# A change to a kernel

A Trainium2 kernel in Tile for eight cores. Each change is traced through the code before it is run; then its result is given, and at the end why.

## The inputs

From the reference program:

~~~python
kernel_name = 'mk_adaln_ffn_d1_seqx_r4_ca6032'
~~~

The reference program's inputs, by name, type and shape, before any split over the cores:

~~~text
x: bfloat16 [8, 512, 256]
cond_256: bfloat16 [8, 64]
L0_cond_q_right: bfloat16 [4, 64]
L0_cond_spectral_gate: bfloat16 [1, 1, 1, 64]
L0_ffn_W_in: bfloat16 [256, 256]
L0_ffn_b_in: bfloat16 [256]
L0_ffn_W_gate: bfloat16 [256, 8]
L0_ffn_b_gate: bfloat16 [8]
L0_ffn_W1: bfloat16 [8, 256, 1024]
L0_ffn_b1: bfloat16 [8, 1024]
L0_ffn_W2: bfloat16 [8, 1024, 256]
L0_ffn_b2: bfloat16 [8, 256]
L0_ffn_W_out: bfloat16 [256, 256]
L0_ffn_b_out: bfloat16 [256]
~~~

## The kernel

This version passes the check below.

~~~python
import concourse.bass as bass
import concourse.tile as tile
from concourse import mybir
from concourse.kernels.custom_comms.operand import DstId, remote_transfer
from concourse.libnrt import PhysicalAddress, get_dma_mask_from_physical, logical_to_physical_core_id
BF = mybir.dt.bfloat16
F16 = mybir.dt.float16
F32 = mybir.dt.float32
I32 = mybir.dt.int32
ALU = mybir.AluOpType
ACT = mybir.ActivationFunctionType
AX = mybir.AxisListType
NG = 8
CAP = 512
NROT = 4
LSEL = [(0, 0, 5, 4, 1), (1, 4, 10, 2, 1), (1, 1, 10, 2, -1), (2, 7, 1, 2, 1), (2, 2, 11, 2, -1), (3, 9, 3, 2, 1), (3, 3, 3, 2, -1)]
RSEL = [(0, 0, 5, 4, 1), (1, 1, 13, 2, 1), (1, 4, 7, 2, -1), (2, 2, 5, 2, 1), (2, 8, 5, 2, -1), (3, 3, 6, 2, 1), (3, 6, 6, 2, -1)]
def input_shard_spec():
    return {"x": (("core_a", "core_b", "hbm"), None, None)}
def kernel(tc, ins, outs):
    nc = tc.nc
    out = outs[0]
    ins = {k: v[:] for k, v in ins.items()}
    x = ins["x"]
    V, S, G, PE, SP = nc.vector, nc.scalar, nc.gpsimd, nc.tensor, nc.sync
    with (
        tc.sbuf_pool(name="const", bufs=1) as cp,
    ):
        with tc.manual_schedule():
            r13 = cp.tile([13, 64], BF, name="r13")
            x_sb = cp.tile([128, 4, 256], BF, name="x_sb")
            win = cp.tile([128, 2, 256], BF, name="win")
            wgate = cp.tile([128, 2, 8], BF, name="wgate")
            rows = cp.tile([1, 264], BF, name="rows")
            bout = cp.tile([1, 256], BF, name="bout")
            b1 = cp.tile([8, 1024], BF, name="b1")
            b2 = cp.tile([8, 256], BF, name="b2")
            wout = cp.tile([128, 2, 256], BF, name="wout")
            half = cp.tile([128, 2], F32, name="half")
            V.memset(half[:], -0.5)
            warm = cp.tile([128, 1], F32, name="warm")
            SP.dma_start(out=r13[0:8], in_=ins["cond_256"])
            S.dma_start(out=r13[8:12], in_=ins["L0_cond_q_right"])
            SP.dma_start(out=win[:], in_=ins["L0_ffn_W_in"].rearrange("(k p) c -> p k c", p=128))
            S.dma_start(out=r13[12:13], in_=ins["L0_cond_spectral_gate"].rearrange("a b c d -> (a b c) d"))
            SP.dma_start(out=x_sb[:], in_=x[0].rearrange("(i p) d -> p i d", p=128))
            S.activation(warm[:], half[:, 0:1], ACT.Exp)
            S.dma_start(out=wgate[:], in_=ins["L0_ffn_W_gate"].rearrange("(k p) c -> p k c", p=128))
            SP.dma_start(out=rows[:, 0:256], in_=ins["L0_ffn_b_in"].unsqueeze(0))
            SP.dma_start(out=rows[:, 256:264], in_=ins["L0_ffn_b_gate"].unsqueeze(0))
            SP.dma_start(out=b1[:], in_=ins["L0_ffn_b1"])
            S.dma_start(out=b2[:], in_=ins["L0_ffn_b2"])
            S.dma_start(out=bout[:], in_=ins["L0_ffn_b_out"].unsqueeze(0))
            every = [cp.tile([128, 7, 256], BF, name=f"every{i}") for i in range(4)]
            yo = [cp.tile([128, 256], BF, name=f"yo{i}") for i in range(4)]
            xb = cp.tile([128, 4, 256], F32, name="xb")
            W1 = cp.tile([128, 8 * 2048], BF, name="w1")
            W2 = cp.tile([128, 8 * 2048], BF, name="w2")
            ident = cp.tile([128, 128], BF, name="ident")
            V.memset(ident[:], 0.0)
            G.affine_select(out=ident[:], in_=ident[:], pattern=[[-1, 128]], compare_op=ALU.not_equal, fill=1.0, base=0, channel_multiplier=1)
            ones = cp.tile([128, 128], BF, name="ones")
            V.memset(ones[:], 1.0)
            sm = cp.tile([13, 45], BF, name="sm")
            V.memset(sm[:], 0.0)
            for base, row0, table in ((16, 8, RSEL), (0, 0, LSEL)):
                for k, st, step, n, sign in table:
                    v = sm[:, base + st : base + st + step * (n - 1) + 1 : step]
                    V.tensor_scalar_mul(v, ident[0:13, row0 + k : row0 + k + 1].to_broadcast([13, n]), float(sign))
            V.tensor_copy(sm[:, 33:45], ident[0:13, 0:12])
            V.tensor_copy(sm[:, 32:33], ident[0:13, 12:13])
            identd = cp.tile([128, 64], BF, name="identd")
            V.tensor_add(identd[:], ident[:, 0:64], ident[:, 64:128])
            tri = cp.tile([128, 128], BF, name="tri")
            G.affine_select(out=tri[:], in_=ones[:], pattern=[[1, 128]], compare_op=ALU.is_gt, fill=0.0, base=0, channel_multiplier=-1)
            rc = cp.tile([128, 4, 152], BF, name="rc")
            ra = rc[:, :, 0:24].rearrange("p i (e c) -> p i e c", c=3)
            G.memset(rc[:, :, 24:], 0.0)
            G.iota(ra[:, :, :, 0], pattern=[[128, 4], [0, 8]], base=0, channel_multiplier=0, allow_small_or_imprecise_dtypes=True)
            G.iota(ra[:, :, :, 1], pattern=[[0, 4], [0, 8]], base=0, channel_multiplier=1, allow_small_or_imprecise_dtypes=True)
            id2 = cp.tile([3, 2], BF, name="id2")
            V.tensor_add(id2[:, 0:1], ident[0:3, 0:1], ident[0:3, 1:2])
            V.tensor_copy(id2[:, 1:2], ident[0:3, 2:3])
            t_sb = cp.tile([128, 4, 256], BF, name="t_sb")
            bias = cp.tile([128, 336], F32, name="bias")
            bcol = bias[:, 0:80].rearrange("p (t e) -> p t e", e=8)
            rr = [cp.tile([3, CAP], BF, name=f"rr{q}") for q in range(4)]
            for q in range(4):
                V.memset(rr[q][:], 0.0)
            weff = cp.tile([128, 2, 256], BF, name="weff")
            with tc.psum_pool(name="ps", bufs=1) as pp:
                def ps(shape, dt, tag):
                    return pp.tile(shape, dt, name=tag, tag=tag)
                def warm_up(tag, n):
                    to = ps([128, 512], F32, tag)
                    for _ in range(n):
                        PE.matmul(to[:], lhsT=ones[:], rhs=ones[:].unsqueeze(1).to_broadcast([128, 4, 128]), start=True, stop=True)
                warm_up("c1", 6)
                pq = ps([128, 61], F32, "b0")
                for h in range(2):
                    o = pq[64 * h : 64 * h + 64]
                    PE.matmul(o[:, 0:8], lhsT=r13[:], rhs=sm[:, 16:32].rearrange("p (k j h) -> p h k j", h=2, j=2)[:, h], start=True, stop=True)
                    PE.matmul(o[:, 8:24], lhsT=r13[:], rhs=sm[:, 0:16], start=True, stop=True)
                    PE.matmul(o[:, 24:37], lhsT=r13[:], rhs=sm[:, 32:45], start=True, stop=True)
                    PE.matmul(o[:, 37:45], lhsT=r13[:], rhs=sm[:, 0:16].rearrange("p (k h j) -> p h k j", h=2, j=4)[:, h], start=True, stop=True)
                    PE.matmul(o[:, 45:61], lhsT=r13[:], rhs=sm[:, 16:32], start=True, stop=True)
                cf = cp.tile([128, 61], F32, name="cf")
                V.tensor_copy(cf[:], pq[:])
                sq = cp.tile([128, 12], F32, name="sq")
                ss = cp.tile([128, 2], F32, name="ss")
                V.tensor_mul(sq[:], cf[:, 25:37], cf[:, 25:37])
                prod = cp.tile([128, 2, 2, 4, 4], F32, name="prod")
                V.tensor_mul(
                    prod[:, 0],
                    cf[:, 8:24].rearrange("p (i k) -> p i k", k=4).unsqueeze(1).to_broadcast([128, 2, 4, 4]),
                    cf[:, 0:8].rearrange("p (k j) -> p j k", j=2).unsqueeze(2).to_broadcast([128, 2, 4, 4]),
                )
                V.reduce_sum(ss[:, 0:1], sq[:, 0:8], axis=AX.X)
                V.reduce_sum(ss[:, 1:2], sq[:, 8:12], axis=AX.X)
                V.tensor_mul(
                    prod[:, 1],
                    cf[:, 37:45].rearrange("p (i k) -> p i k", k=4).unsqueeze(2).to_broadcast([128, 2, 4, 4]),
                    cf[:, 45:61].rearrange("p (k j) -> p j k", j=4).unsqueeze(1).to_broadcast([128, 2, 4, 4]),
                )
                V.tensor_scalar_add(ss[:], ss[:], 1e-8)
                rs = cp.tile([128, 2], F32, name="rs")
                G.tensor_tensor(out=rs[:], in0=ss[:], in1=half[:], op=ALU.pow)
                ios = cp.tile([128, 1024], F16, name="ios")
                G.iota(ios[:], pattern=[[1, 1024]], base=1, channel_multiplier=0, allow_small_or_imprecise_dtypes=True)
                G.dma_start(out=wout[:], in_=ins["L0_ffn_W_out"].rearrange("(k p) c -> p k c", p=128))
                iot = cp.tile([128, 512], F16, name="iot")
                G.iota(iot[:], pattern=[[1, 512]], base=0, channel_multiplier=0, allow_small_or_imprecise_dtypes=True)
                ee = [cp.tile([128, 2, CAP], BF, name=f"ee{q}") for q in range(2)]
                for q in range(2):
                    G.memset(ee[q][:], 0.0)
                A = cp.tile([128, 16], F32, name="A")
                V.reduce_sum(A[:], prod[:].rearrange("p a b c k -> p (a b c) k"), axis=AX.X)
                winT = cp.tile([128, 2, 256], BF, name="winT")
                pt = ps([128, 512], BF, "b1")
                for c in range(2):
                    for k in range(2):
                        PE.transpose(pt[:, 256 * c + 128 * k : 256 * c + 128 * k + 128], win[:, k, 128 * c : 128 * c + 128], ident[:])
                S.copy(winT[:].rearrange("p a b -> p (a b)"), pt[:])
                xT = cp.tile([128, 2, 512], BF, name="xT")
                def transpose_x(k):
                    pt = ps([128, 512], BF, f"a{k}")
                    for i in range(4):
                        PE.transpose(pt[:, 128 * i : 128 * i + 128], x_sb[:, i, 128 * k : 128 * k + 128], ident[:])
                    return pt
                pt2 = [None] * 3
                def start_t(q, tag, n):
                    pt2[q] = ps([128, n, 256], F32, tag)
                    PE.matmul(pt2[q][:], lhsT=ones[0:1, :], rhs=rows[:, 0:256].unsqueeze(1).to_broadcast([1, n, 256]), start=True, stop=False)
                pt = transpose_x(0)
                V.tensor_copy(xT[:, 0, :], pt[:])
                start_t(1, "d1", 1)
                scl = cp.tile([128, 1], F32, name="scl")
                V.scalar_tensor_tensor(out=scl[:], in0=rs[:, 0:1], scalar=rs[:, 1:2], in1=cf[:, 24:25], op0=ALU.mult, op1=ALU.mult)
                AA = cp.tile([128, 16], F32, name="AA")
                V.tensor_scalar_mul(AA[:], A[:], scl[:])
                pg = ps([128, 4, 8], F32, "c0")
                for h in range(2):
                    for j in range(4):
                        for c in range(2):
                            PE.matmul(pg[64 * h : 64 * h + 64, j, :], lhsT=winT[:, c, 64 * j : 64 * j + 64], rhs=wgate[:, c, :], start=(c == 0), stop=(c == 1))
                wg1 = cp.tile([128, 4, 8], F32, name="wg1")
                S.copy(wg1[:], pg[:])
                pt = transpose_x(1)
                S.copy(xT[:, 1, :], pt[:])
                pbi = ps([128, 2, 128], F32, "b1")
                for c in range(2):
                    PE.matmul(pbi[:, c, :], lhsT=rows[:, 128 * c : 128 * c + 128], rhs=ones[0:1, :], start=True, stop=True)
                binc = cp.tile([128, 2, 128], BF, name="binc")
                S.copy(binc[:], pbi[:])
                start_t(0, "a0", 2)
                lg = ps([128, 4, 8], F32, "b0")
                PE.matmul(lg[:], lhsT=ones[0:1, :], rhs=rows[:, 256:264].unsqueeze(1).to_broadcast([1, 4, 8]), start=True, stop=False)
                pd = ps([128, 336], F32, "d0")
                PE.matmul(pd[:, 80:336], lhsT=ones[0:1, :], rhs=bout[:], start=True, stop=True)
                for t in range(10):
                    src = b1[:, 128 * t : 128 * t + 128] if t < 8 else b2[:, 128 * t - 1024 : 128 * t - 896]
                    PE.matmul(pd[:, 8 * t : 8 * t + 8], lhsT=src, rhs=ident[0:8, 0:8], start=True, stop=True)
                warm_up("c1", 3)
                prw = cp.tile([128, 2, 8, 4], F32, name="prw")
                V.tensor_mul(
                    prw[:],
                    AA[:, 0:8].rearrange("p (k j) -> p k j", j=4).unsqueeze(2).to_broadcast([128, 2, 8, 4]),
                    wg1[:].rearrange("p j e -> p e j").unsqueeze(1).to_broadcast([128, 2, 8, 4]),
                )
                wlf = cp.tile([128, 2, 8], F32, name="wlf")
                wl = cp.tile([128, 2, 2, 8], BF, name="wl")
                with nc.allow_low_precision("the second term holds what the first one's rounding leaves"):
                    V.reduce_sum(wl[:, 0], prw[:], axis=AX.X)
                V.reduce_sum(wlf[:], prw[:], axis=AX.X)
                V.tensor_sub(wl[:, 1], wlf[:], wl[:, 0])
                Tb = cp.tile([128, 8, 64], BF, name="Tb")
                for n in range(8):
                    if n in (1, 4, 7):
                        S.mul(Tb[:, n, :], identd[:], AA[:, 8 + n : 9 + n])
                    else:
                        V.tensor_scalar_mul(Tb[:, n, :], identd[:], AA[:, 8 + n : 9 + n])
                S.copy(bias[:], pd[:])
                Tbv = Tb[:].rearrange("p (k j) d -> p k (j d)", k=2)
                for i in range(4):
                    for k in range(2):
                        for q in range(2):
                            PE.matmul(lg[:, i, :], lhsT=xT[:, k, 128 * i : 128 * i + 128], rhs=wl[:, q, k, :], start=False, stop=False)
                for c in range(2):
                    PE.matmul(lg[:], lhsT=binc[:, c, :], rhs=wgate[:, c, :].unsqueeze(1).to_broadcast([128, 4, 8]), start=False, stop=(c == 1))
                pw = ps([128, 2, 256], F32, "c0")
                for j in range(2):
                    for k in range(2):
                        PE.matmul(pw[:, j, :], lhsT=Tbv[:, k, 128 * j : 128 * j + 128], rhs=win[:, k, :], start=(k == 0), stop=(k == 1))
                srt = cp.tile([128, 4, 8], F32, name="srt")
                for i in range(4):
                    V.max(out=srt[:, i, :], in_=lg[:, i, :])
                mask = cp.tile([128, 4, 8], BF, name="mask")
                V.tensor_tensor(mask[:], lg[:], srt[:, :, 1:2].to_broadcast([128, 4, 8]), op=ALU.is_ge)
                dl = cp.tile([128, 4, 8], F32, name="dl")
                V.tensor_sub(dl[:], lg[:], srt[:, :, 0:1].to_broadcast([128, 4, 8]))
                ex = cp.tile([128, 4, 8], F32, name="ex")
                S.copy(weff[:], pw[:])
                S.activation(ex[:], dl[:], ACT.Exp)
                G.tensor_mul(ra[:, :, :, 2], ex[:], mask[:])
                se = [cp.tile([128, 4, CAP], BF, name=f"se{q}") for q in range(3)]
                def shapes(eng, counts=None):
                    name = eng.engine.name
                    regs = [eng.alloc_register(f"n{e}_{name}") for e in range(8)]
                    one = eng.alloc_register(f"one_{name}")
                    eng.reg_mov(one, 1)
                    for c in range(0, 8 if counts is None else 32, 8):
                        eng.reg_load(regs, (icnt if counts is None else counts)[0:1, c : c + 8])
                        for q in range(0, 8, 4):
                            to = [eng.shape_register(c + q + e) for e in range(4)]
                            eng.move_shape(to, [[(one, regs[q + e]), (one, one), (one, one), (one, one)] for e in range(4)])
                            yield from to
                def make_s(e, parts=range(4)):
                    for i in parts:
                        ii = V.tensor_scalar(
                            out=se[e % 3][:, i, :].shape_from_register(rd[e]), in0=ios[:, 0:CAP].shape_from_register(rd[e]),
                            scalar1=sl[:, i, e : e + 1], scalar2=None, op0=ALU.is_equal,
                        )
                    return ii
                warm_up("b1", 1)
                pc = ps([128, 4, 8], F32, "c1")
                for i in range(4):
                    PE.matmul(pc[:, i:4, :], lhsT=ones[:], rhs=mask[:, i : i + 1, :].to_broadcast([128, 4 - i, 8]), start=(i == 0), stop=(i == 3))
                sl_ps = ps([128, 4, 8], F32, "b1")
                PE.matmul(sl_ps[:], lhsT=tri[:], rhs=mask[:], start=True, stop=False)
                for j in range(3):
                    PE.matmul(sl_ps[:, j + 1 : 4, :], lhsT=ones[:], rhs=mask[:, j : j + 1, :].to_broadcast([128, 3 - j, 8]), start=False, stop=False)
                PE.matmul(sl_ps[:].rearrange("p i e -> p (i e)"), lhsT=ones[0:1, :], rhs=ones[0:1, 0:32], start=False, stop=True)
                icnt = cp.tile([1, 8], I32, name="icnt")
                V.tensor_scalar_max(icnt[:], pc[0:1, 3, :], 1.0)
                icut = cp.tile([1, 8, 4], I32, name="icut")
                V.tensor_scalar_max(icut[:], pc[0:1].rearrange("p i e -> p e i"), 1.0)
                sl = cp.tile([128, 4, 8], F32, name="sl")
                V.tensor_mul(sl[:], sl_ps[:], mask[:])
                rd_ = shapes(V)
                rd = [next(rd_) for _ in range(4)]
                make_s(0)
                ra_ = list(shapes(S))
                start_t(2, "a1", 1)
                for i in range(4):
                    o = pt2[i // 2 + i // 3][:, i % 2 if i < 2 else 0, :]
                    for k in range(2):
                        PE.matmul(o, lhsT=xT[:, k, 128 * i : 128 * i + 128], rhs=weff[:, k, :], start=False, stop=(i > 0 and k == 1))
                S.copy(t_sb[:, 0:2, :], pt2[0][:])
                V.tensor_copy(t_sb[:, 2, :], pt2[1][:, 0, :])
                S.copy(t_sb[:, 3, :], pt2[2][:, 0, :])
                rd += list(rd_)
                G.tensor_add(xb[:], x_sb[:], bias[:, 80:336].unsqueeze(1).to_broadcast([128, 4, 256]))
                warm_up("c0", 1)
                rp_ = shapes(PE, icut[:].rearrange("p e i -> p (e i)"))
                rp = [next(rp_) for _ in range(8)]
                cnt = cp.tile([128, 8], F32, name="cnt")
                incl = cp.tile([128, 8], F32, name="incl")
                base = cp.tile([128, 8], F32, name="base")
                ibase = cp.tile([1, 8], I32, name="ibase")
                V.tensor_copy(cnt[:], pc[:, 3, :])
                short = cp.tile([1, 8, 8], F32, name="short")
                nshort = cp.tile([1, 8], F32, name="nshort")
                ineed = cp.tile([1, 8], I32, name="ineed")
                den = cp.tile([128, 4], F32, name="den")
        tk = cp.tile([3, 1024 + CAP], BF, name="tk")
        xs = [cp.tile([128, 2, CAP], BF, name=f"xs{q}") for q in range(2)]
        mids = [cp.tile([128, 8, CAP], BF, name=f"mid{q}") for q in range(2)]
        eo = cp.tile([128, 2, 1024 + CAP], BF, name="eo")
        Pm = [cp.tile([128, 512], BF, name=f"P{g}") for g in range(NG)]
        ys = [cp.tile([128, 256], BF, name=f"y{g}") for g in range(NG)]
        tkw = cp.tile([128, NG, 2], F32, name="tkw")
        names = [f"sW{j}" for j in range(16)] + ["sS", "sA", "sD", "sE", "sF", "sG", "pR", "pE", "sK", "sP", "pC", "sO", "sC"]
        sem = {n: tc.alloc_semaphore(n) for n in names}
        with tc.psum_pool(name="ffn", bufs=1) as fp:
            rot = [fp.tile([128, 512], F32, name=f"rot{q}") for q in range(NROT)]
            pe2 = [[fp.tile([128, 512], F32, name=f"pe{q}{h}") for h in range(2)] for q in range(2)]
            po = [pe2[i // 2][i % 2][:, 0:256] for i in range(4)]
            prog, uses = [], []
            def use(kind, a, t, eng):
                prog.append(("use", len(uses)))
                uses.append((kind, a, t, eng))
            for h in range(2):
                use("X", 0, h, "AD"[h])
            for e in range(8):
                for t in range(8):
                    use("M", e, t, "D" if t % 2 and (t < 7 or e > 5) else "A")
                    if t == 2 and e < 7:
                        for h in range(2):
                            use("X", e + 1, h, "A")
                    if t == 4 and e < 7:
                        use("R", e + 1, 0, "D")
                    if (e, t) == (0, 1):
                        use("R", 0, 0, "D")
                    k = 8 * e + t
                    if 4 <= k < 63:
                        prog.append(("W", (k - 4) // 8, (k - 4) % 8))
                    if k == 62:
                        prog.append(("W", 7, 3))
                    if k == 55:
                        use("T", 0, 0, "D")
            for t in range(4, 8):
                prog.append(("W", 7, t))
            for g in range(NG):
                use("Y", g, 0, "D" if g % 2 else "A")
            for i in range(4):
                prog.append(("C", i))
            nth = {"A": 0, "D": 0}
            order = []
            for kind, a, t, eng in uses:
                nth[eng] += 1
                order.append((eng, nth[eng]))
            at = {u[:3]: i for i, u in enumerate(uses)}
            done = {
                (sem["sO"], 4): [xb, W1, W2, eo, *xs, *mids, *rot, *pe2[0], *pe2[1], *se, tk, *rr, id2, ios, iot, sl, rc, bias, icut, ibase, ineed, den, cnt, base, incl, short, nshort, t_sb, wout, *ys, *Pm, tkw, *ee],
            }
            for i in range(4):
                done.setdefault((sem["sO"], i + 1), []).append(yo[i])
            with tc.tile_critical(name="ffn", done=done):
                for e in range(8):
                    q = slice(2048 * e, 2048 * e + 2048)
                    SP.dma_start(out=W1[:, q].rearrange("p (k c) -> p k c", k=2), in_=ins["L0_ffn_W1"][e].rearrange("(k p) c -> p k c", p=128)).then_inc(sem[f"sW{2 * e}"], 16)
                    SP.dma_start(out=W2[:, q].rearrange("p (k c) -> p k c", k=8), in_=ins["L0_ffn_W2"][e].rearrange("(k p) c -> p k c", p=128)).then_inc(sem[f"sW{2 * e + 1}"], 16)
                def evac(eng, u, r):
                    kind, a, t, _ = uses[u]
                    inc = sem["sA" if eng is S else "sD"]
                    b = rot[u % NROT]
                    if kind == "X" and eng is V:
                        ii = V.tensor_copy(xs[a % 2][:, t, :].shape_from_register(r), b[:].shape_from_register(r))
                    elif kind == "X":
                        ii = eng.activation(xs[a % 2][:, t, :].shape_from_register(r), b[:].shape_from_register(r), ACT.Copy)
                    elif kind == "M":
                        o, i_ = mids[a % 2][:, t, :].shape_from_register(r), b[:].shape_from_register(r)
                        if eng is S:
                            ii = eng.activation(o, i_, ACT.Relu, bias=bcol[:, t, a : a + 1])
                        else:
                            ii = eng.tensor_scalar(out=o, in0=i_, scalar1=bcol[:, t, a : a + 1], scalar2=0.0, op0=ALU.add, op1=ALU.max)
                    elif kind == "T":
                        ii = eng.tensor_copy(tkw[:], b[:, 0 : 2 * NG].rearrange("p (g c) -> p g c", c=2))
                    elif kind == "R":
                        if a >= 4:
                            eng.wait_ge(sem["sK"], a - 3)
                        ii = eng.tensor_copy(rr[a % 4][:].shape_from_register(r), b[0:3].shape_from_register(r))
                    else:
                        ii = (eng.copy if eng is S else eng.tensor_copy)(ys[a][:], b[:, 0:256])
                    ii._wait_ge(sem["pR"], u + 1)
                    ii.then_inc(inc, 1)
                def evac_e(eng, e, h):
                    dst, src = ee[e % 2][:, h, :].shape_from_register(ra_[e] if eng is S else rd[e]), pe2[e % 2][h][:].shape_from_register(ra_[e] if eng is S else rd[e])
                    if e >= 2 and h == 0:
                        eng.wait_ge(sem["sG"], e - 1)
                    if eng is S:
                        ii = S.activation(dst, src, ACT.Identity, bias=bcol[:, 8 + h, e : e + 1])
                    else:
                        eng.wait_ge(sem["sG"], 6)
                        ii = V.tensor_scalar(out=dst, in0=src, scalar1=bcol[:, 8 + h, e : e + 1], scalar2=None, op0=ALU.add)
                    ii._wait_ge(sem["pE"], e + 1)
                    return ii
                G.wait_ge(sem["sC"], 3)
                _, first = nc.values_load_multi_w_load_instructions(ibase[0:1, :], engines=[mybir.EngineType.Pool], min_val=0, max_val=1024)
                def place(e):
                    G.wait_ge(sem["sD"], order[at[("R", e, 0)]][1])
                    if e:
                        G.wait_ge(sem["sK"], e)
                    G.tensor_copy(tk[:, bass.ds(first[e], CAP)], rr[e % 4][:]).then_inc(sem["sK"], 1)
                for e in range(2):
                    place(e)
                for e in range(7):
                    if e < 6:
                        place(e + 2)
                    G.wait_ge(sem["sE"], e + 1)
                    if e:
                        G.wait_ge(sem["sG"], e)
                    G.tensor_copy(eo[:, :, bass.ds(first[e], CAP)], ee[e % 2][:]).then_inc(sem["sG"], 1)
                def mine(letter, e):
                    return [u for u, (kind, a, t, eng) in enumerate(uses) if eng == letter and at_expert[u] == e]
                at_expert, cur = {}, -1
                for step in prog:
                    if step[0] == "use":
                        kind, a, t, eng = uses[step[1]]
                        if kind == "M":
                            cur = a
                        if kind == "Y":
                            cur = 8
                        at_expert[step[1]] = cur
                for u in mine("A", -1):
                    evac(S, u, ra_[0])
                for e in range(8):
                    us = mine("A", e)
                    for n, u in enumerate(us):
                        evac(S, u, ra_[uses[u][1]])
                        kind, t = uses[u][0], uses[u][2]
                        if e and (kind, t) == ("M", 4):
                            evac_e(S, e - 1, 0)
                        if e and (kind, t) == ("M", 6):
                            evac_e(S, e - 1, 1).then_inc(sem["sE"], 1)
                evac_e(S, 7, 0).then_inc(sem["sF"], 1)
                for u in mine("A", 8):
                    evac(S, u, None)
                def make_p(g):
                    V.wait_ge(sem["sD"], order[at[("T", 0, 0)]][1])
                    V.tensor_scalar(
                        out=Pm[g][:], in0=iot[:], scalar1=tkw[:, g, 0:1], scalar2=tkw[:, g, 1:2], op0=ALU.is_equal, op1=ALU.mult
                    ).then_inc(sem["sP"], 1)
                chain = [
                    lambda: V.tensor_tensor_scan(out=incl[:], data0=cnt[:], data1=cnt[:], initial=0.0, op0=ALU.add, op1=ALU.bypass),
                    lambda: V.tensor_sub(base[:], incl[:], cnt[:]),
                    lambda: V.tensor_scalar_min(ibase[:], base[0:1, :], 1024.0),
                    lambda: V.reduce_sum(den[:], ra[:, :, :, 2], axis=AX.X),
                    lambda: V.reciprocal(den[:], den[:]),
                    lambda: V.tensor_tensor(short[:], incl[0:1, :].unsqueeze(1).to_broadcast([1, 8, 8]), ios[0:1, 127:1024:128].unsqueeze(2).to_broadcast([1, 8, 8]), op=ALU.is_lt),
                    lambda: V.reduce_sum(nshort[:], short[:], axis=AX.X),
                    lambda: V.tensor_scalar(out=ineed[:], in0=nshort[:], scalar1=7.0, scalar2=1.0, op0=ALU.min, op1=ALU.add),
                ]
                def link(n):
                    ii = chain[n]()
                    if n:
                        ii._wait_ge(sem["sC"], n)
                    ii.then_inc(sem["sC"], 1)
                def part(e, parts):
                    if e and parts[0] == 0:
                        V.wait_ge(sem["pR"], at[("R", e - 1, 0)] + 1)
                    ii = make_s(e + 2, parts)
                    if parts[-1] == 3:
                        ii.then_inc(sem["sS"], 1)
                extra = {}
                def put(e, t, *work):
                    extra.setdefault(("M", e, t), []).append(work)
                for n in range(3):
                    extra.setdefault(("X", 0, 1), []).append((link, n))
                for n in range(3, len(chain)):
                    put((n - 3) // 3, 2 * ((n - 3) % 3) + 1, link, n)
                for e in range(6):
                    put(e, 1, part, e, [0])
                    put(e, 3, part, e, [1])
                    put(e, 5, part, e, [2, 3])
                for g in range(NG):
                    put(7, g // 2 * 2 + 1, make_p, g)
                make_s(1).then_inc(sem["sS"], 1)
                for u in mine("D", -1):
                    evac(V, u, rd[0])
                    for f, *args in extra.pop(uses[u][:3], ()):
                        f(*args)
                for e in range(8):
                    for u in mine("D", e):
                        evac(V, u, rd[uses[u][1]])
                        for f, *args in extra.pop(uses[u][:3], ()):
                            f(*args)
                assert not extra
                last = V.value_load(ibase[0:1, 7:8], min_val=0, max_val=1024)
                evac_e(V, 7, 1).then_inc(sem["sF"], 1)
                V.wait_ge(sem["sF"], 2)
                V.wait_ge(sem["sG"], 7)
                V.tensor_copy(eo[:, :, bass.ds(last, CAP)], ee[1][:]).then_inc(sem["sG"], 1)
                for u in mine("D", 8):
                    evac(V, u, None)
                for i in range(4):
                    V.scalar_tensor_tensor(out=yo[i][:], in0=po[i], scalar=den[:, i : i + 1], in1=xb[:, i, :], op0=ALU.mult, op1=ALU.add)._wait_ge(sem["pC"], i + 1).then_inc(sem["sO"], 1)
                seen = {}
                waits = []
                def need(name, n):
                    if seen.get(name, 0) < n:
                        seen[name] = n
                        waits.append((name, n))
                def evacuated(u):
                    need("sA" if order[u][0] == "A" else "sD", order[u][1])
                def mm(*args, **kw):
                    for name, n in waits[:-1]:
                        PE.wait_ge(sem[name], n)
                    ii = PE.matmul(*args, **kw)
                    if waits:
                        ii._wait_ge(sem[waits[-1][0]], waits[-1][1])
                    waits.clear()
                    return ii
                rn = [PE.alloc_register(f"need{g}") for g in range(NG)]
                for step in prog:
                    if step[0] == "use":
                        u = step[1]
                        kind, a, t, eng = uses[u]
                        b = rot[u % NROT]
                        if u >= NROT:
                            evacuated(u - NROT)
                        if kind == "X":
                            if t == 0 and a >= 1:
                                need("sS", a)
                            for i in reversed(range(4)):
                                r = rp[4 * a + i]
                                ii = mm(b[:].shape_from_register(r), lhsT=t_sb[:, i, 128 * t : 128 * t + 128], rhs=se[a % 3][:, i, :].shape_from_register(r), start=(i == 3), stop=(i == 0))
                        elif kind == "M":
                            if t == 0 and a % 2 and a < 7:
                                rp += [next(rp_) for _ in range(8)]
                            if t == 0 and a == 6:
                                PE.wait_ge(sem["sC"], len(chain))
                                PE.reg_load(rn, ineed[0:1, :])
                            if t == 0:
                                need(f"sW{2 * a}", 16)
                                evacuated(at[("X", a, 0)])
                                evacuated(at[("X", a, 1)])
                            for k in range(2):
                                c = 2048 * a + 1024 * k + 128 * t
                                ii = mm(b[:].shape_from_register(rp[4 * a + 3]), lhsT=W1[:, c : c + 128], rhs=xs[a % 2][:, k, :].shape_from_register(rp[4 * a + 3]), start=(k == 0), stop=(k == 1))
                        elif kind == "T":
                            need("sK", 8)
                            for g in range(NG):
                                ii = mm(b[:, 2 * g : 2 * g + 2], lhsT=tk[:, 128 * g : 128 * g + 128], rhs=id2[:], start=True, stop=True)
                        elif kind == "R":
                            for i in reversed(range(4)):
                                r = rp[4 * a + i]
                                ii = mm(b[:].shape_from_register(r), lhsT=rc[:, i, 3 * a : 3 * a + 128], rhs=se[a % 3][:, i, :].shape_from_register(r), start=(i == 3), stop=(i == 0))
                        else:
                            PE.wait_ge(sem["sG"], rn[a])
                            for h in range(2):
                                ii = mm(b[:, 0:256], lhsT=eo[:, h, 128 * a : 128 * a + 128], rhs=wout[:, h, :], start=(h == 0), stop=(h == 1))
                        ii.then_inc(sem["pR"], 1)
                    elif step[0] == "W":
                        _, e, t = step
                        if t == 0:
                            need(f"sW{2 * e + 1}", 16)
                            if e >= 2:
                                need("sE", e - 1)
                        evacuated(at[("M", e, t)])
                        for h in range(2):
                            c = 2048 * e + 256 * t + 128 * h
                            ii = mm(pe2[e % 2][h][:].shape_from_register(rp[4 * e + 3]), lhsT=W2[:, c : c + 128], rhs=mids[e % 2][:, t, :].shape_from_register(rp[4 * e + 3]), start=(t == 0), stop=(t == 7))
                        if t == 7:
                            ii.then_inc(sem["pE"], 1)
                    else:
                        i = step[1]
                        need("sE", 7)
                        need("sF", 2)
                        for g in range(NG):
                            need("sP", g + 1)
                            evacuated(at[("Y", g, 0)])
                            ii = mm(po[i], lhsT=Pm[g][:, 128 * i : 128 * i + 128], rhs=ys[g][:], start=(g == 0), stop=(g == NG - 1))
                        ii.then_inc(sem["pC"], 1)
        with tc.collective(replica_groups=[list(range(8))], shared_outs=[e[:] for e in every], sems=4) as cc:
            for arm in tc.SwitchCoreId([mybir.EngineType.Pool, mybir.EngineType.SP], n=512):
                here = int(arm) % 128
                rank = arm.logical % 8
                cores = [logical_to_physical_core_id(arm.logical - rank + r, arm.node_id_4, trn_type="TRN2") for r in range(8)]
                to = PhysicalAddress.from_phys(cores[0])
                if rank:
                    for i in range(4):
                        cc.remote_dma_fused([remote_transfer(
                            dst_ids=[DstId(rid=to.rid, pnc=to.pnc)],
                            dma_engine_mask=get_dma_mask_from_physical(here, cores[0]),
                            remote_sem=cc.sems[i].sem,
                            src=yo[i][:],
                            dst=every[i][:, rank - 1, :],
                        )])
                else:
                    cc.wait_entry_barrier(synchronizes=[every[3][:]])
                    n = sum(get_dma_mask_from_physical(c, here).bit_count() for c in cores[1:])
                    for i in range(4):
                        q = slice(128 * i, 128 * i + 128)
                        cc.wait_inc(cc.sems[i], n, acquire=[every[i][:]])
                        SP.dma_start(out=out[0, q], in_=yo[i][:])
                        if i:
                            SP.dma_start(out=out[1:8, 128 * i - 128 : 128 * i].rearrange("r p d -> p r d"), in_=every[i - 1][:])
                    SP.dma_start(out=out[1:8, q].rearrange("r p d -> p r d"), in_=every[3][:])
~~~

## The check

Each version is built for the chip and then run in the instruction-level simulator with its race detector on. The run must end, and the outputs must be finite and agree with the reference within bounds. A version can fail by a data race, a semaphore race, a deadlock, NaN or inf, wrong values, a read of memory that it has not written, or a refusal by the build. The simulator fills memory that was never written with NaN and refuses most reads of bytes that still belong to an earlier tile. Tile gives a tile its slot at its first write; tiles of one tag take their slots in the order in which the code first writes them, while other ready work may be reordered; a deadlock over slots is found when the kernel is built. The race detector takes semaphore waits and drains, with what follows from them, as order. Queue order serves between TensorE's matmuls and transposes, except in the row-tile case below; on another engine it does not order a compute instruction's write after an earlier compute instruction's read, whatever the distance. It also counts as data races, when nothing orders them, two engines on one PSUM bank and 32-partition quadrant, reads included; two matmuls from different row tiles of one tiling mode into one bank and quadrant; and two Pool instructions in which different Q7 cores both read or both write the same 16 partitions, the cores being counted from each operand's start partition. A wait on an engine's compute instruction covers its earlier compute instructions. Most reads of SBUF or PSUM bytes last written under another tensor's name are refused, padding included.

## Change 1, to the kernel above

~~~diff
--- before.py
+++ after.py
@@ -301,22 +301,23 @@
                 uses.append((kind, a, t, eng))
             for h in range(2):
                 use("X", 0, h, "AD"[h])
+            use("R", 0, 0, "D")
+            use("X", 1, 0, "A")
             for e in range(8):
                 for t in range(8):
-                    use("M", e, t, "D" if t % 2 and (t < 7 or e > 5) else "A")
+                    use("M", e, t, "DA"[t % 2 == 0])
                     if t == 2 and e < 7:
                         for h in range(2):
-                            use("X", e + 1, h, "A")
-                    if t == 4 and e < 7:
+                            if e or h:
+                                use("X", e + 1, h, "A")
+                    if t == 1 and e < 7:
                         use("R", e + 1, 0, "D")
-                    if (e, t) == (0, 1):
-                        use("R", 0, 0, "D")
                     k = 8 * e + t
                     if 4 <= k < 63:
                         prog.append(("W", (k - 4) // 8, (k - 4) % 8))
                     if k == 62:
                         prog.append(("W", 7, 3))
-                    if k == 55:
+                    if k == 54:
                         use("T", 0, 0, "D")
             for t in range(4, 8):
                 prog.append(("W", 7, t))
@@ -375,6 +376,8 @@
                         ii = V.tensor_scalar(out=dst, in0=src, scalar1=bcol[:, 8 + h, e : e + 1], scalar2=None, op0=ALU.add)
                     ii._wait_ge(sem["pE"], e + 1)
                     return ii
+                def make_p(eng, g):
+                    return eng.tensor_scalar(out=Pm[g][:], in0=iot[:], scalar1=tkw[:, g, 0:1], scalar2=tkw[:, g, 1:2], op0=ALU.is_equal, op1=ALU.mult)
                 G.wait_ge(sem["sC"], 3)
                 _, first = nc.values_load_multi_w_load_instructions(ibase[0:1, :], engines=[mybir.EngineType.Pool], min_val=0, max_val=1024)
                 def place(e):
@@ -387,6 +390,10 @@
                 for e in range(7):
                     if e < 6:
                         place(e + 2)
+                    else:
+                        G.wait_ge(sem["sD"], order[at[("T", 0, 0)]][1])
+                        for g in (6, 7):
+                            make_p(G, g).then_inc(sem["sK"], 1)
                     G.wait_ge(sem["sE"], e + 1)
                     if e:
                         G.wait_ge(sem["sG"], e)
@@ -403,7 +410,7 @@
                             cur = 8
                         at_expert[step[1]] = cur
                 for u in mine("A", -1):
-                    evac(S, u, ra_[0])
+                    evac(S, u, ra_[uses[u][1]])
                 for e in range(8):
                     us = mine("A", e)
                     for n, u in enumerate(us):
@@ -416,11 +423,6 @@
                 evac_e(S, 7, 0).then_inc(sem["sF"], 1)
                 for u in mine("A", 8):
                     evac(S, u, None)
-                def make_p(g):
-                    V.wait_ge(sem["sD"], order[at[("T", 0, 0)]][1])
-                    V.tensor_scalar(
-                        out=Pm[g][:], in0=iot[:], scalar1=tkw[:, g, 0:1], scalar2=tkw[:, g, 1:2], op0=ALU.is_equal, op1=ALU.mult
-                    ).then_inc(sem["sP"], 1)
                 chain = [
                     lambda: V.tensor_tensor_scan(out=incl[:], data0=cnt[:], data1=cnt[:], initial=0.0, op0=ALU.add, op1=ALU.bypass),
                     lambda: V.tensor_sub(base[:], incl[:], cnt[:]),
@@ -453,11 +455,14 @@
                     put(e, 1, part, e, [0])
                     put(e, 3, part, e, [1])
                     put(e, 5, part, e, [2, 3])
-                for g in range(NG):
-                    put(7, g // 2 * 2 + 1, make_p, g)
+                def p(g):
+                    V.wait_ge(sem["sD"], order[at[("T", 0, 0)]][1])
+                    make_p(V, g).then_inc(sem["sP"], 1)
+                for g, (e, t) in enumerate([(6, 7), (6, 7), (7, 1), (7, 3), (7, 5), (7, 7)]):
+                    put(e, t, p, g)
                 make_s(1).then_inc(sem["sS"], 1)
                 for u in mine("D", -1):
-                    evac(V, u, rd[0])
+                    evac(V, u, rd[uses[u][1]])
                     for f, *args in extra.pop(uses[u][:3], ()):
                         f(*args)
                 for e in range(8):
@@ -500,8 +505,7 @@
                         if u >= NROT:
                             evacuated(u - NROT)
                         if kind == "X":
-                            if t == 0 and a >= 1:
-                                need("sS", a)
+                            need("sS", a)
                             for i in reversed(range(4)):
                                 r = rp[4 * a + i]
                                 ii = mm(b[:].shape_from_register(r), lhsT=t_sb[:, i, 128 * t : 128 * t + 128], rhs=se[a % 3][:, i, :].shape_from_register(r), start=(i == 3), stop=(i == 0))
@@ -523,6 +527,7 @@
                             for g in range(NG):
                                 ii = mm(b[:, 2 * g : 2 * g + 2], lhsT=tk[:, 128 * g : 128 * g + 128], rhs=id2[:], start=True, stop=True)
                         elif kind == "R":
+                            need("sS", a)
                             for i in reversed(range(4)):
                                 r = rp[4 * a + i]
                                 ii = mm(b[:].shape_from_register(r), lhsT=rc[:, i, 3 * a : 3 * a + 128], rhs=se[a % 3][:, i, :].shape_from_register(r), start=(i == 3), stop=(i == 0))
@@ -548,7 +553,7 @@
                         need("sE", 7)
                         need("sF", 2)
                         for g in range(NG):
-                            need("sP", g + 1)
+                            need("sP" if g < 6 else "sK", g + 1 if g < 6 else g + 3)
                             evacuated(at[("Y", g, 0)])
                             ii = mm(po[i], lhsT=Pm[g][:, 128 * i : 128 * i + 128], rhs=ys[g][:], start=(g == 0), stop=(g == NG - 1))
                         ii.then_inc(sem["pC"], 1)
~~~

### Trace

1. Hunks in order.
 - Use list: R(0) and X(1,0) move ahead of M(0,0). M engines become A for even t and D for odd t. X(e+1,h) stays at t=2 except X(1,0). R(e+1) moves from t=4 to t=1, and T from k=55 to k=54. This renumbers u, the `rot` banks, pR, sA and sD.
 - `make_p(eng, g)` becomes generic.
 - Pool builds Pm[6] and Pm[7] after a wait on T's sD, incrementing sK.
 - S's prologue takes `ra_[uses[u][1]]`.
 - The old make_p goes, its sD wait with it. `p(g)` brings that wait back on V for g=0..5, at (6,7) twice, then (7,1), (7,3), (7,5), (7,7).
 - V's prologue takes `rd[uses[u][1]]`.
 - X needs sS a for both h, and R needs sS a.
 - C waits sP g+1 for g<6, else sK g+3.

2. New numbering by hand: u0 X00 A, u1 X01 D, u2 R0 D, u3 X10 A, u4 M00 A, u5 M01 D, u6 R1 D, u7 M02 A, u8 X11 A, u9 M03 D. Banks are u%4. From u4 on, PE calls `evacuated(u - NROT)`, so u4 waits for u0's evacuation and u8 for u4's. `order` and `at` are computed from the same list. `mine` yields ascending u per engine, since `at_expert` never decreases (u0..u3 are at -1). The increments of sA and sD therefore arrive in the counted order.

3. Does X10 at u3 hang on sS 1? V's first instruction in the critical section is `make_s(1).then_inc(sem["sS"], 1)`, which waits on nothing from PE. X10 gets through. For a=0, `need` tests 0 < 0 and adds no wait; make_s(0) was written before the critical section.

4. Are the shape registers there in time? `rp` holds 8 entries at first, experts 0 and 1, so X10 (rp[4..7]) and R1 are served. At M(1,0), `rp += [next(rp_) ...]` brings 16 entries; R2 at (1,1) reads rp[8..11] after it. R4 at (3,1) follows M(3,0), and R6 at (5,1) follows M(5,0). R3, R5 and R7 belong to experts already loaded. X10's evacuation uses `ra_[1]`, the same expert's count, where `ra_[0]` would have been wrong.

5. Is se[a%3] ready for the earlier R? R(e+1) at (e,1) needs sS e+1. make_s(e+1) finishes in `part(e-1, [2, 3])` after M(e-1,5). R1 needs sS 1; R7 at (6,1) needs 7, given by part(5) at (5,5). The new `need("sS", a)` supplies the order.

6. Can make_s(e+2) overwrite se[(e-1)%3] while X(e-1) still reads it? The wait `V.wait_ge(sem["pR"], at[("R", e - 1, 0)] + 1)` used to cover X(e-1), because R came after X. Now R(e-1) is at (e-2,1) and X(e-1) at (e-2,2), so that wait alone falls short. But part(e,[0]) is an extra of ("M", e, 1), issued on V after `evac(V, u, ...)`, whose `ii._wait_ge(sem["pR"], u + 1)` is for M(e,1). PE issues X(e-1) well before M(e,1): for e=3, X2 is at (1,2) and M(3,1) two experts later. The Trainium skill's TensorE page says matmuls complete in program order, so M(e,1)'s increment covers them. For e=1 the readers are u0, u1, u2, all before M(1,1). Ordered by a wait V has already passed.

7. rr reuse with R earlier: R(a) for a>=4 waits sK a-3. R4 at (3,1) needs place(0); R7 at (6,1) needs sK 4, place(3). Pool runs place(3) in loop trip 1, after sE 1, which S gives at (1,6). No cycle, and the reader of rr[a%4] is covered.

8. xs and mids. X10 writes xs[1] for the first time. X(2) at (1,2) follows M(0,7) on PE, and its evacuation waits pR, so xs[0] is free. M(a,0) calls `evacuated` for both X halves. mids[e%2][:, t] is rewritten by M(e,t), after W(e-2,t) at k=8(e-2)+t+4. W(e,t) waits for M(e,t) on whichever engine `order` names, so M(e,7) moving to V is followed.

9. S's hooks on ("M", 4) and ("M", 6): both t are even, hence on A for every e. evac_e(e-1,0) waits pE e; W(e-1,7) is at k=8e+3, before M(e,4). The sG waits are unchanged: expert 6 at (7,4) needs sG 5, and Pool trip 4 gives it after place(6), whose R6 was at (5,1).

10. Does T at (6,6) hang? It needs sK 8. Pool's trip 5 runs place(7) after trip 4's copy, which needs sE 5 from S at (5,6). R7's evacuation at (6,1) lies earlier on V. W(4,7) is at k=43. All of these precede T in PE order, so PE waits but is released. T's bank waits for u-4 as any use does.

11. The extras. Links sit on X01, (0,1), (0,3), (0,5), (1,1), (1,3); parts on t=1, 3, 5; p on (6,7) and odd t of expert 7. All are D uses, so every key is popped and `assert not extra` holds. T, used after M(6,6), is evacuated on V before M(6,7), so p(0) waits for a count V has already issued. Six increments of sP in order g=0..5 match g+1.

12. Pool's make_p. Trip 6 waits for T's sD, so tkw is written. iot was written before the critical section. Operands are SBUF: fp16 in, bf16 out, two fp32 [128,1] scalars with equal dtype; no PSUM. All start at partition 0, so each Q7 core keeps its own partitions. Pm[6], Pm[7] and eo are distinct tiles. Pool's is_equal and mult in tensor_scalar: the Trainium skill lists no op restriction against it, which leaves a small open legality question.

13. sK values: place(7) makes 8. T's matmul waited for 8 and Pool waits for T, so 9 and 10 come strictly later, from one engine; a wait on 10 covers both. C needs 9 for g=6 and 10 for g=7. No earlier wait exceeds 8, so the new increments cannot release any wait early.

14. The tail: Pool's make_p waits only for T, then copies expert 6 at sE 7, giving sG 7. V's last copy needs sF 2 and sG 7, neither behind V. Y waits sG rn, at most 8, and V gives 8 before its own Y evacuations. C's wait on sK also places Pool's writes of Pm before sO 4, which `done` uses.

15. Weighing. Nothing fails in the printed lines. The riskiest new access is the rewrite of se[(e-1)%3], whose own wait on R no longer covers X(e-1); M(e,1)'s `_wait_ge(sem["pR"], u + 1)`, just before it on V, closes it. The remaining doubt is the Pool tensor_scalar form. The forecast is a pass.

Verdict before the run: it passes the check (chance of passing: 86 in 100).

### Result

The version passed the check.

## Why change 1 passed

A near version failed with a data race:

~~~text
concourse.bass_interp.WorkerRaceCondition: Worker process crashed during simulation: 1 (exit code 1), 2 (exit code 1), 3 (exit code 1), 4 (exit code 1), 5 (exit code 1), 6 (exit code 1), 7 (exit code 1), 8 (exit code 1)
Worker 1 raised bass_rust.RaceCondition: Single-core race (core 0)
READ(se2_351) without proper synchronization with prior op WRITE(se2_351) which is DVE instruction #83, but this READ is only synchronized with DVE instructions through #79.
[cut]
~~~

From that version to this one:

~~~diff
--- before.py
+++ after.py
@@ -311,5 +311,5 @@
                             if e or h:
                                 use("X", e + 1, h, "A")
-                    if t == 0 and e < 7:
+                    if t == 1 and e < 7:
                         use("R", e + 1, 0, "D")
                     k = 8 * e + t
@@ -318,5 +318,5 @@
                     if k == 62:
                         prog.append(("W", 7, 3))
-                    if k == 53:
+                    if k == 54:
                         use("T", 0, 0, "D")
             for t in range(4, 8):
@@ -455,6 +455,5 @@
                     put(e, 1, part, e, [0])
                     put(e, 3, part, e, [1])
-                    put(e, 5, part, e, [2])
-                    put(e, 7, part, e, [3])
+                    put(e, 5, part, e, [2, 3])
                 def p(g):
                     V.wait_ge(sem["sD"], order[at[("T", 0, 0)]][1])
@@ -507,6 +506,5 @@
                             evacuated(u - NROT)
                         if kind == "X":
-                            if t == 0 and a >= 1:
-                                need("sS", a)
+                            need("sS", a)
                             for i in reversed(range(4)):
                                 r = rp[4 * a + i]
@@ -530,4 +528,5 @@
                                 ii = mm(b[:, 2 * g : 2 * g + 2], lhsT=tk[:, 128 * g : 128 * g + 128], rhs=id2[:], start=True, stop=True)
                         elif kind == "R":
+                            need("sS", a)
                             for i in reversed(range(4)):
                                 r = rp[4 * a + i]
~~~

The place most easily broken is the read of `se[a%3]` by R. In the kernel before the change, `R(e+1)` at t=4 came after `X(e+1)` at t=2, so PE had already passed X's `need("sS", a)`. Now R(2) at (1,1) precedes X(2) at (1,2). Only R's own `need("sS", a)` puts V's `make_s` writes before that read. R(2)'s bank wait is for M(0,6), on S. M(1,1)'s is for M(0,5), whose evacuation precedes `part(0, [2, 3])` on V.

The near version had R at `t == 0` without that line, and its last part at t=7. R(2) at (1,0) then waits only for M(0,5)'s evacuation. On V there follow link 5, part [2], M(0,7)'s evacuation and part [3]: four instructions on. The message has the same gap, synchronized "through #79", write #83. So the pair is likely part [3] of expert 2 and R(2)'s first matmul, since `reversed(range(4))` reads i=3 first; the message names neither matmul nor expert. The rule, that a cross-engine read needs a wait covering the write, is in the check's text and the message; the Trainium skill's overview agrees that engines synchronize only through semaphores.

Moving R to t=1 without the new `need` was not run.

The trace in hindsight. The forecast was right. Step 5 decided it: it asked whether `se[a%3]` is ready for the earlier R and named `need("sS", a)` as supplying the order, which the near version's race confirms. Step 6 closed the opposite hazard, the rewrite of `se`, and step 15 ranked that rewrite as riskiest. One slip: step 4, "brings 16 entries"; `range(8)` brings 8, making 16 in `rp`, so its indices hold. Step 12's open doubt over Pool's `tensor_scalar` is settled for the build and simulator only; a chip was not run.

To carry over. When a consumer is moved ahead of another consumer whose wait had covered it, check that the moved one waits itself for the last producer part, since ring-slot waits on other evacuations may stop a few instructions short.
